# Small-table row selection moved from fp32 to three-part bf16 matmuls, with the table split shared between the scalar and vector engines

A Trainium2 kernel in raw Bass, reviewed for correctness before it was run.

## The reference

~~~python
import numpy as np
import jax
import jax.numpy as jnp
def _softmax(x, axis=-1):
    return jax.nn.softmax(x, axis=axis)
def _gelu(x):
    return jax.nn.gelu(x, approximate=True)
def _silu(x):
    return jax.nn.silu(x)
def _sigmoid(x):
    return jax.nn.sigmoid(x)
def _layernorm(x, axis=-1, eps=1e-05):
    m = jnp.mean(x, axis=axis, keepdims=True)
    v = jnp.var(x, axis=axis, keepdims=True)
    return (x - m) / jnp.sqrt(v + eps)
def _scatter_add(tgt, idx, src, axis=0):
    return tgt.at[idx].add(src)
def _segment_sum(src, seg, n):
    return jax.ops.segment_sum(src, seg, n)
kernel_name = 'mk_dlrm_tower_d1_rec_r8_f0e18f'
def setup_inputs(seed: int=0):
    np.random.seed(seed)
    _w = jnp.asarray
    def _rec_inputs():
        import jax
        import jax.numpy as jnp
        _tk = jax.random.key(seed)
        dense_ctx = jax.random.normal(jax.random.fold_in(_tk, 190), (512, 16), jnp.float32)
        ids = jnp.stack([jax.random.randint(jax.random.fold_in(_tk, 200 + f), (512,), 0, v, jnp.int32) for f, v in enumerate([1250, 125000, 125000, 125000, 12500, 125000, 1000, 1250, 125000, 1000, 1000, 125000, 1250, 1250, 1250, 125000, 1000, 1000, 12500, 125000, 125000, 1250, 1250, 12500, 1250, 12500, 1000, 1000, 1000, 1250, 1250, 125000, 1250, 1250, 12500, 12500, 125000, 125000, 1250, 1000, 125000, 12500, 1000, 12500, 1000, 125000, 12500, 1250, 1250, 12500])], axis=1)
        tbl_0 = 0.05 * jax.random.normal(jax.random.fold_in(_tk, 500 + 0), (1250, 16), jnp.float32)
        tbl_1 = 0.05 * jax.random.normal(jax.random.fold_in(_tk, 500 + 1), (125000, 16), jnp.float32)
        tbl_2 = 0.05 * jax.random.normal(jax.random.fold_in(_tk, 500 + 2), (125000, 16), jnp.float32)
        tbl_3 = 0.05 * jax.random.normal(jax.random.fold_in(_tk, 500 + 3), (125000, 16), jnp.float32)
        tbl_4 = 0.05 * jax.random.normal(jax.random.fold_in(_tk, 500 + 4), (12500, 16), jnp.float32)
        tbl_5 = 0.05 * jax.random.normal(jax.random.fold_in(_tk, 500 + 5), (125000, 16), jnp.float32)
        tbl_6 = 0.05 * jax.random.normal(jax.random.fold_in(_tk, 500 + 6), (1000, 16), jnp.float32)
        tbl_7 = 0.05 * jax.random.normal(jax.random.fold_in(_tk, 500 + 7), (1250, 16), jnp.float32)
        tbl_8 = 0.05 * jax.random.normal(jax.random.fold_in(_tk, 500 + 8), (125000, 16), jnp.float32)
        tbl_9 = 0.05 * jax.random.normal(jax.random.fold_in(_tk, 500 + 9), (1000, 16), jnp.float32)
        tbl_10 = 0.05 * jax.random.normal(jax.random.fold_in(_tk, 500 + 10), (1000, 16), jnp.float32)
        tbl_11 = 0.05 * jax.random.normal(jax.random.fold_in(_tk, 500 + 11), (125000, 16), jnp.float32)
        tbl_12 = 0.05 * jax.random.normal(jax.random.fold_in(_tk, 500 + 12), (1250, 16), jnp.float32)
        tbl_13 = 0.05 * jax.random.normal(jax.random.fold_in(_tk, 500 + 13), (1250, 16), jnp.float32)
        tbl_14 = 0.05 * jax.random.normal(jax.random.fold_in(_tk, 500 + 14), (1250, 16), jnp.float32)
        tbl_15 = 0.05 * jax.random.normal(jax.random.fold_in(_tk, 500 + 15), (125000, 16), jnp.float32)
        tbl_16 = 0.05 * jax.random.normal(jax.random.fold_in(_tk, 500 + 16), (1000, 16), jnp.float32)
        tbl_17 = 0.05 * jax.random.normal(jax.random.fold_in(_tk, 500 + 17), (1000, 16), jnp.float32)
        tbl_18 = 0.05 * jax.random.normal(jax.random.fold_in(_tk, 500 + 18), (12500, 16), jnp.float32)
        tbl_19 = 0.05 * jax.random.normal(jax.random.fold_in(_tk, 500 + 19), (125000, 16), jnp.float32)
        tbl_20 = 0.05 * jax.random.normal(jax.random.fold_in(_tk, 500 + 20), (125000, 16), jnp.float32)
        tbl_21 = 0.05 * jax.random.normal(jax.random.fold_in(_tk, 500 + 21), (1250, 16), jnp.float32)
        tbl_22 = 0.05 * jax.random.normal(jax.random.fold_in(_tk, 500 + 22), (1250, 16), jnp.float32)
        tbl_23 = 0.05 * jax.random.normal(jax.random.fold_in(_tk, 500 + 23), (12500, 16), jnp.float32)
        tbl_24 = 0.05 * jax.random.normal(jax.random.fold_in(_tk, 500 + 24), (1250, 16), jnp.float32)
        tbl_25 = 0.05 * jax.random.normal(jax.random.fold_in(_tk, 500 + 25), (12500, 16), jnp.float32)
        tbl_26 = 0.05 * jax.random.normal(jax.random.fold_in(_tk, 500 + 26), (1000, 16), jnp.float32)
        tbl_27 = 0.05 * jax.random.normal(jax.random.fold_in(_tk, 500 + 27), (1000, 16), jnp.float32)
        tbl_28 = 0.05 * jax.random.normal(jax.random.fold_in(_tk, 500 + 28), (1000, 16), jnp.float32)
        tbl_29 = 0.05 * jax.random.normal(jax.random.fold_in(_tk, 500 + 29), (1250, 16), jnp.float32)
        tbl_30 = 0.05 * jax.random.normal(jax.random.fold_in(_tk, 500 + 30), (1250, 16), jnp.float32)
        tbl_31 = 0.05 * jax.random.normal(jax.random.fold_in(_tk, 500 + 31), (125000, 16), jnp.float32)
        tbl_32 = 0.05 * jax.random.normal(jax.random.fold_in(_tk, 500 + 32), (1250, 16), jnp.float32)
        tbl_33 = 0.05 * jax.random.normal(jax.random.fold_in(_tk, 500 + 33), (1250, 16), jnp.float32)
        tbl_34 = 0.05 * jax.random.normal(jax.random.fold_in(_tk, 500 + 34), (12500, 16), jnp.float32)
        tbl_35 = 0.05 * jax.random.normal(jax.random.fold_in(_tk, 500 + 35), (12500, 16), jnp.float32)
        tbl_36 = 0.05 * jax.random.normal(jax.random.fold_in(_tk, 500 + 36), (125000, 16), jnp.float32)
        tbl_37 = 0.05 * jax.random.normal(jax.random.fold_in(_tk, 500 + 37), (125000, 16), jnp.float32)
        tbl_38 = 0.05 * jax.random.normal(jax.random.fold_in(_tk, 500 + 38), (1250, 16), jnp.float32)
        tbl_39 = 0.05 * jax.random.normal(jax.random.fold_in(_tk, 500 + 39), (1000, 16), jnp.float32)
        tbl_40 = 0.05 * jax.random.normal(jax.random.fold_in(_tk, 500 + 40), (125000, 16), jnp.float32)
        tbl_41 = 0.05 * jax.random.normal(jax.random.fold_in(_tk, 500 + 41), (12500, 16), jnp.float32)
        tbl_42 = 0.05 * jax.random.normal(jax.random.fold_in(_tk, 500 + 42), (1000, 16), jnp.float32)
        tbl_43 = 0.05 * jax.random.normal(jax.random.fold_in(_tk, 500 + 43), (12500, 16), jnp.float32)
        tbl_44 = 0.05 * jax.random.normal(jax.random.fold_in(_tk, 500 + 44), (1000, 16), jnp.float32)
        tbl_45 = 0.05 * jax.random.normal(jax.random.fold_in(_tk, 500 + 45), (125000, 16), jnp.float32)
        tbl_46 = 0.05 * jax.random.normal(jax.random.fold_in(_tk, 500 + 46), (12500, 16), jnp.float32)
        tbl_47 = 0.05 * jax.random.normal(jax.random.fold_in(_tk, 500 + 47), (1250, 16), jnp.float32)
        tbl_48 = 0.05 * jax.random.normal(jax.random.fold_in(_tk, 500 + 48), (1250, 16), jnp.float32)
        tbl_49 = 0.05 * jax.random.normal(jax.random.fold_in(_tk, 500 + 49), (12500, 16), jnp.float32)
        _rk = jax.random.fold_in(_tk, 7)
        W_top1 = 0.0283866 * jax.random.normal(jax.random.fold_in(_tk, 801), (1241, 512), jnp.float32)
        W_top2 = 0.0441942 * jax.random.normal(jax.random.fold_in(_tk, 802), (512, 256), jnp.float32)
        W_top3 = 0.0625 * jax.random.normal(jax.random.fold_in(_tk, 803), (256, 1), jnp.float32)
        b_top1 = jnp.zeros((512,), jnp.float32)
        b_top2 = jnp.zeros((256,), jnp.float32)
        return (dense_ctx, ids, tbl_0, tbl_1, tbl_2, tbl_3, tbl_4, tbl_5, tbl_6, tbl_7, tbl_8, tbl_9, tbl_10, tbl_11, tbl_12, tbl_13, tbl_14, tbl_15, tbl_16, tbl_17, tbl_18, tbl_19, tbl_20, tbl_21, tbl_22, tbl_23, tbl_24, tbl_25, tbl_26, tbl_27, tbl_28, tbl_29, tbl_30, tbl_31, tbl_32, tbl_33, tbl_34, tbl_35, tbl_36, tbl_37, tbl_38, tbl_39, tbl_40, tbl_41, tbl_42, tbl_43, tbl_44, tbl_45, tbl_46, tbl_47, tbl_48, tbl_49, W_top1, b_top1, W_top2, b_top2, W_top3)
    dense_ctx, ids, tbl_0, tbl_1, tbl_2, tbl_3, tbl_4, tbl_5, tbl_6, tbl_7, tbl_8, tbl_9, tbl_10, tbl_11, tbl_12, tbl_13, tbl_14, tbl_15, tbl_16, tbl_17, tbl_18, tbl_19, tbl_20, tbl_21, tbl_22, tbl_23, tbl_24, tbl_25, tbl_26, tbl_27, tbl_28, tbl_29, tbl_30, tbl_31, tbl_32, tbl_33, tbl_34, tbl_35, tbl_36, tbl_37, tbl_38, tbl_39, tbl_40, tbl_41, tbl_42, tbl_43, tbl_44, tbl_45, tbl_46, tbl_47, tbl_48, tbl_49, W_top1, b_top1, W_top2, b_top2, W_top3 = _rec_inputs()
    def _L0_rec_setup():
        import jax, jax.numpy as jnp
        import numpy as np
        _NUM_FIELDS = 50
        _I_IDX, _J_IDX = np.triu_indices(_NUM_FIELDS, k=1)
        key = jax.random.key(seed)
        x = jax.random.normal(key, (2048, _NUM_FIELDS, 16), dtype=jnp.float32)
        return {'x': x}
    _L0_rec_all = _L0_rec_setup()
    _L0_rec_in = {k: v for k, v in _L0_rec_all.items() if k in ()}
    del _L0_rec_all
    return {'dense_ctx': dense_ctx, 'ids': ids, 'tbl_0': tbl_0, 'tbl_1': tbl_1, 'tbl_2': tbl_2, 'tbl_3': tbl_3, 'tbl_4': tbl_4, 'tbl_5': tbl_5, 'tbl_6': tbl_6, 'tbl_7': tbl_7, 'tbl_8': tbl_8, 'tbl_9': tbl_9, 'tbl_10': tbl_10, 'tbl_11': tbl_11, 'tbl_12': tbl_12, 'tbl_13': tbl_13, 'tbl_14': tbl_14, 'tbl_15': tbl_15, 'tbl_16': tbl_16, 'tbl_17': tbl_17, 'tbl_18': tbl_18, 'tbl_19': tbl_19, 'tbl_20': tbl_20, 'tbl_21': tbl_21, 'tbl_22': tbl_22, 'tbl_23': tbl_23, 'tbl_24': tbl_24, 'tbl_25': tbl_25, 'tbl_26': tbl_26, 'tbl_27': tbl_27, 'tbl_28': tbl_28, 'tbl_29': tbl_29, 'tbl_30': tbl_30, 'tbl_31': tbl_31, 'tbl_32': tbl_32, 'tbl_33': tbl_33, 'tbl_34': tbl_34, 'tbl_35': tbl_35, 'tbl_36': tbl_36, 'tbl_37': tbl_37, 'tbl_38': tbl_38, 'tbl_39': tbl_39, 'tbl_40': tbl_40, 'tbl_41': tbl_41, 'tbl_42': tbl_42, 'tbl_43': tbl_43, 'tbl_44': tbl_44, 'tbl_45': tbl_45, 'tbl_46': tbl_46, 'tbl_47': tbl_47, 'tbl_48': tbl_48, 'tbl_49': tbl_49, 'W_top1': W_top1, 'b_top1': b_top1, 'W_top2': W_top2, 'b_top2': b_top2, 'W_top3': W_top3}
def reference(dense_ctx, ids, tbl_0, tbl_1, tbl_2, tbl_3, tbl_4, tbl_5, tbl_6, tbl_7, tbl_8, tbl_9, tbl_10, tbl_11, tbl_12, tbl_13, tbl_14, tbl_15, tbl_16, tbl_17, tbl_18, tbl_19, tbl_20, tbl_21, tbl_22, tbl_23, tbl_24, tbl_25, tbl_26, tbl_27, tbl_28, tbl_29, tbl_30, tbl_31, tbl_32, tbl_33, tbl_34, tbl_35, tbl_36, tbl_37, tbl_38, tbl_39, tbl_40, tbl_41, tbl_42, tbl_43, tbl_44, tbl_45, tbl_46, tbl_47, tbl_48, tbl_49, W_top1, b_top1, W_top2, b_top2, W_top3):
    import jax
    import jax.numpy as jnp
    def _L0_rec_ref(x):
        import jax, jax.numpy as jnp
        import numpy as np
        _NUM_FIELDS = 50
        _I_IDX, _J_IDX = np.triu_indices(_NUM_FIELDS, k=1)
        gram = jnp.einsum('bid,bjd->bij', x, x)
        return gram[:, _I_IDX, _J_IDX]
    e = jnp.stack([tbl_0[ids[:, 0]], tbl_1[ids[:, 1]], tbl_2[ids[:, 2]], tbl_3[ids[:, 3]], tbl_4[ids[:, 4]], tbl_5[ids[:, 5]], tbl_6[ids[:, 6]], tbl_7[ids[:, 7]], tbl_8[ids[:, 8]], tbl_9[ids[:, 9]], tbl_10[ids[:, 10]], tbl_11[ids[:, 11]], tbl_12[ids[:, 12]], tbl_13[ids[:, 13]], tbl_14[ids[:, 14]], tbl_15[ids[:, 15]], tbl_16[ids[:, 16]], tbl_17[ids[:, 17]], tbl_18[ids[:, 18]], tbl_19[ids[:, 19]], tbl_20[ids[:, 20]], tbl_21[ids[:, 21]], tbl_22[ids[:, 22]], tbl_23[ids[:, 23]], tbl_24[ids[:, 24]], tbl_25[ids[:, 25]], tbl_26[ids[:, 26]], tbl_27[ids[:, 27]], tbl_28[ids[:, 28]], tbl_29[ids[:, 29]], tbl_30[ids[:, 30]], tbl_31[ids[:, 31]], tbl_32[ids[:, 32]], tbl_33[ids[:, 33]], tbl_34[ids[:, 34]], tbl_35[ids[:, 35]], tbl_36[ids[:, 36]], tbl_37[ids[:, 37]], tbl_38[ids[:, 38]], tbl_39[ids[:, 39]], tbl_40[ids[:, 40]], tbl_41[ids[:, 41]], tbl_42[ids[:, 42]], tbl_43[ids[:, 43]], tbl_44[ids[:, 44]], tbl_45[ids[:, 45]], tbl_46[ids[:, 46]], tbl_47[ids[:, 47]], tbl_48[ids[:, 48]], tbl_49[ids[:, 49]]], axis=1)
    z = _L0_rec_ref(e)
    z = z.reshape(z.shape[0], -1)
    h = jnp.concatenate([z, dense_ctx], axis=1)
    h = jnp.maximum(h @ W_top1 + b_top1, 0.0)
    h = jnp.maximum(h @ W_top2 + b_top2, 0.0)
    y = h @ W_top3
    return y
_drawn_inputs = setup_inputs
def setup_inputs(seed=0):
    import zlib
    import numpy as np
    out = dict(_drawn_inputs(seed))
    spreads = {'b_top1': (0.0, 0.1), 'b_top2': (0.0, 0.1)}
    factors = {'tbl_0': 5.47,
     'tbl_1': 4.897,
     'tbl_2': 4.37,
     'tbl_3': 4.44,
     'tbl_4': 4.58,
     'tbl_5': 4.837,
     'tbl_6': 4.315,
     'tbl_7': 4.59,
     'tbl_8': 4.895,
     'tbl_9': 4.638,
     'tbl_10': 4.604,
     'tbl_11': 4.541,
     'tbl_12': 4.307,
     'tbl_13': 4.873,
     'tbl_14': 4.717,
     'tbl_15': 4.489,
     'tbl_16': 4.89,
     'tbl_17': 4.095,
     'tbl_18': 4.721,
     'tbl_19': 5.069,
     'tbl_20': 4.494,
     'tbl_21': 4.711,
     'tbl_22': 4.774,
     'tbl_23': 5.031,
     'tbl_24': 4.527,
     'tbl_25': 4.565,
     'tbl_26': 4.634,
     'tbl_27': 5.207,
     'tbl_28': 4.58,
     'tbl_29': 4.836,
     'tbl_30': 4.932,
     'tbl_31': 5.642,
     'tbl_32': 5.038,
     'tbl_33': 4.625,
     'tbl_34': 5.383,
     'tbl_35': 4.492,
     'tbl_36': 4.617,
     'tbl_37': 4.506,
     'tbl_38': 4.659,
     'tbl_39': 4.278,
     'tbl_40': 4.789,
     'tbl_41': 5.145,
     'tbl_42': 4.726,
     'tbl_43': 4.671,
     'tbl_44': 4.854,
     'tbl_45': 4.564,
     'tbl_46': 4.642,
     'tbl_47': 4.179,
     'tbl_48': 4.746,
     'tbl_49': 4.822}
    for name, (base, spread) in spreads.items():
        noise = np.random.default_rng([zlib.crc32(name.encode()), seed]).standard_normal(out[name].shape)
        drawn = base * np.exp(spread * noise) if base else spread * noise
        out[name] = jnp.asarray(drawn.astype(out[name].dtype))
    for name, factor in factors.items():
        out[name] = (out[name] * factor).astype(out[name].dtype)
    return out
~~~

## The kernel before

This version passed the check below.

~~~python
import itertools
from contextlib import ExitStack
import numpy as np
import concourse.bass as bass
from concourse import mybir
P = 128
B = 512
TILES = B // P
F = 50
D = 16
ROWS = [1250, 125000, 125000, 125000, 12500, 125000, 1000, 1250, 125000, 1000, 1000, 125000, 1250,
        1250, 1250, 125000, 1000, 1000, 12500, 125000, 125000, 1250, 1250, 12500, 1250, 12500, 1000,
        1000, 1000, 1250, 1250, 125000, 1250, 1250, 12500, 12500, 125000, 125000, 1250, 1000, 125000,
        12500, 1000, 12500, 1000, 125000, 12500, 1250, 1250, 12500]
R = 10
SMALL = [f for f in range(F) if ROWS[f] <= R * P]
LARGE = [f for f in range(F) if ROWS[f] > R * P]
SLOTS = SMALL + LARGE
NS = len(SMALL)
NL = len(LARGE)
H1 = 512
H2 = 256
Q = 4
QP = P // Q
HALF = QP // 2
SEG = 64
WIDE = F - 1 - QP
CH = WIDE
JU = HALF // 2
UNITS = 2 * (Q // 2)
BC = 4
SC = 3
AHEAD = 3
LAG = 2
LEAD = [0, 5, 5, 6]
NBC = -(-NS // BC)
NSC = -(-NS // SC)
ROUND = 1.5 * 2 ** 23
TABLE_PARTS = [(0, 2 * SC), (2 * SC, 5 * SC), (5 * SC, NS)]
def field_groups(size):
    return [(a, min(a + size, NS)) for a in range(0, NS, size)]
def broadcasts_sent(n):
    if n == 0:
        return 0
    t, u = divmod(n - 1, NSC)
    return min(NBC * TILES, NBC * t + -(-field_groups(SC)[u][1] // BC) + AHEAD)
def selections_sent(t, u):
    return min(NSC * TILES, NSC * (t + 2) + NSC * (u + 1) // UNITS)
def build_tower(nc, ids, ids_t, ctx_t, small, w1, w2, b2, w3, ident_in, iota_in, out, *tables):
    f32 = mybir.dt.float32
    bf16 = mybir.dt.bfloat16
    i32 = mybir.dt.int32
    ALU = mybir.AluOpType
    ACT = mybir.ActivationFunctionType
    AX = mybir.AxisListType
    ctx = ExitStack()
    with ctx:
        def sb(name, shape, dt=f32):
            return ctx.enter_context(nc.sbuf_tensor(name, shape, dt))
        def ps(name, shape):
            return ctx.enter_context(nc.psum_tensor(name, shape, f32))
        def sem(name):
            return ctx.enter_context(nc.semaphore(name))
        ids_sb = sb("ids_sb", [P, TILES, F], i32)
        ids_t_sb = sb("ids_t_sb", [NS, B], i32)
        ident = sb("ident", [P, P])
        iota = sb("iota", [P, 2 + R])
        table = sb("table", [P, NS, R * D])
        w1_sb = sb("w1_sb", [P, CH, H1])
        w2_sb = sb("w2_sb", [P, H1 // P, H2])
        b2_sb = sb("b2_sb", [1, H2])
        w3_sb = sb("w3_sb", [P, H2])
        select = sb("select", [NS, NS, P], bf16)
        quot_f = sb("quot_f", [NS, B])
        quot_t = sb("quot_t", [NS, B], bf16)
        quot = sb("quot", [P, TILES, NS])
        rem = sb("rem", [P, TILES, NS])
        mask = sb("mask", [P, TILES, NS, R])
        onehot = sb("onehot", [P, 2, NS, P])
        square = sb("square", [P, BC * P])
        picked = sb("picked", [P, 3, SC, D, R])
        zeros = sb("zeros", [P, D])
        emb = sb("emb", [P, TILES, F, 2 * D])
        cols = sb("cols", [P, 2, QP, F])
        z = sb("z", [P, 2, CH, P])
        ones = sb("ones", [1, P])
        h1 = sb("h1", [P, H1])
        h1t = sb("h1t", [P, H1 // P, P])
        h2w = sb("h2w", [P, H2])
        y = sb("y", [P, TILES])
        gram = ps("gram", [P, Q, 512])
        p1 = ps("p1", [P, H1])
        pt = ps("pt", [P, H1 // P, P])
        psm = ps("psm", [P, 2, 512])
        ids_loaded = sem("ids_loaded")
        ids_t_loaded = sem("ids_t_loaded")
        consts_loaded = sem("consts_loaded")
        tables_loaded = [sem(f"tables_loaded{n}") for n in range(len(TABLE_PARTS))]
        w1_loaded = sem("w1_loaded")
        w2_loaded = sem("w2_loaded")
        ctx_loaded = [sem(f"ctx_loaded{i}") for i in range(2)]
        gathered = [sem(f"gathered{t}") for t in range(TILES)]
        select_ready = sem("select_ready")
        quot_ready = sem("quot_ready")
        z_cleared = sem("z_cleared")
        bcast_made = sem("bcast_made")
        bcast_used = sem("bcast_used")
        onehot_ready = sem("onehot_ready")
        rows_made = sem("rows_made")
        rows_used = sem("rows_used")
        folded = sem("folded")
        zeros_ready = sem("zeros_ready")
        padded = sem("padded")
        z_padded = sem("z_padded")
        cols_ready = sem("cols_ready")
        gram_made = sem("gram_made")
        z_low = sem("z_low")
        z_high = sem("z_high")
        z_used = sem("z_used")
        h1_ready = sem("h1_ready")
        h1t_made = sem("h1t_made")
        h1t_ready = sem("h1t_ready")
        p2_made = sem("p2_made")
        p2_used = sem("p2_used")
        y_ready = sem("y_ready")
        stored = sem("stored")
        act_step = sem("act_step")
        dve_step = sem("dve_step")
        block = ctx.enter_context(nc.Block())
        sums = [p1[:], psm[:, 1, :]]
        pt_flat = pt[:].rearrange("p k b -> p (k b)")
        def copy_unit(copy, t, u, h):
            r, qp = divmod(u, Q // 2)
            base = SEG * h
            zt = z[:, t % 2, :, :].rearrange("p c (q j) -> p q j c", q=Q)
            j0 = HALF * h + JU * r
            q = slice(2 * qp, 2 * qp + 2)
            g = gram[:, q, 0:JU * (F - 1)].rearrange("p q (j y) -> p q j y", j=JU)
            copy(zt[0:F, q, j0:j0 + JU, 0:WIDE], g[base:base + F, :, :, QP:QP + WIDE])
            copy(zt[SEG:SEG + QP, q, j0:j0 + JU, 0:QP // 2], g[base:base + QP, :, :, 0:QP:2])
            return copy(zt[SEG + QP:P, q, j0:j0 + JU, 0:QP // 2], g[base:base + QP, :, :, 1:QP:2])
        @block.sync
        def _(sp):
            sp.dma_start(ids_sb[:], ids).then_inc(ids_loaded, 16)
            sp.dma_start(ids_t_sb[:], ids_t).then_inc(ids_t_loaded, 16)
            sp.dma_start(iota[:], iota_in).then_inc(consts_loaded, 16)
            sp.dma_start(ident[:], ident_in).then_inc(consts_loaded, 16)
            for n, (a, b) in enumerate(TABLE_PARTS):
                sp.dma_start(table[:, a:b, :], small.rearrange("p (s c) -> p s c", s=NS)[:, a:b, :]
                             ).then_inc(tables_loaded[n], 16)
            sp.dma_start(w1_sb[:], w1.rearrange("p (c n) -> p c n", c=CH)).then_inc(w1_loaded, 16)
            sp.dma_start(w2_sb[:], w2.rearrange("(k p) n -> p k n", p=P)).then_inc(w2_loaded, 16)
            sp.dma_start(b2_sb[:], b2).then_inc(w2_loaded, 16)
            sp.dma_start(w3_sb[:], w3.to_broadcast([P, H2])).then_inc(w2_loaded, 16)
            sp.wait_ge(z_cleared, 1)
            for t in range(TILES):
                if t >= 2:
                    sp.wait_ge(z_used, t - 1)
                sp.dma_start(z[SEG:SEG + D, t % 2, CH - 1, :], ctx_t[:, t, :]).then_inc(ctx_loaded[t % 2], 16)
            sp.wait_ge(y_ready, TILES)
            sp.dma_start(out.rearrange("(p t) o -> p (t o)", t=TILES), y[:]).then_inc(stored, 16)
            sp.wait_ge(stored, 16)
        @block.gpsimd
        def _(pool):
            pool.wait_ge(ids_loaded, 16)
            for t in range(TILES):
                for s in range(NS, F):
                    nc.gpsimd.indirect_dma_start(
                        emb[:, t, s, 0:D], None, tables[s - NS],
                        bass.IndirectOffsetOnAxis(ap=ids_sb[:, t, s:s + 1], axis=0),
                    ).then_inc(gathered[t], 16)
        @block.scalar
        def _(act):
            act.wait_ge(consts_loaded, 32)
            nc.scalar.activation(select[:], ident[0:NS, 0:NS].unsqueeze(2).to_broadcast([NS, NS, P]),
                                 ACT.Copy).then_inc(select_ready, 1)
            def onehots(t):
                groups = field_groups(BC)
                for u, (a, b) in enumerate(groups):
                    n = NBC * t + u
                    act.wait_ge(bcast_made, n + 1)
                    if n >= 1:
                        act.wait_ge(onehot_ready, n)
                    nc.scalar.activation(square[:, 0:(b - a) * P], pt_flat[:, 0:(b - a) * P], ACT.Square,
                                         bias=iota[:, 1 + R:2 + R]).then_inc(bcast_used, 1)
                    if t >= 2 and u == 0:
                        act.wait_ge(rows_made, NSC * (t - 1))
                    act.wait_ge(bcast_used, n + 1)
                    nc.scalar.activation(onehot[:, t % 2, a:b, :],
                                         square[:, 0:(b - a) * P].rearrange("p (f b) -> p f b", b=P),
                                         ACT.Relu, bias=1.0, scale=-1.0).then_inc(onehot_ready, 1)
                    yield
            def pad(t):
                nc.scalar.copy(emb[:, t, :, D:], zeros[:].unsqueeze(1).to_broadcast([P, F, D])).then_inc(padded, 1)
            def clear(n):
                zb, c0 = n % 2, CH // 2 * (n // 2)
                c1 = CH if n // 2 else CH // 2
                nc.scalar.copy(z[QP:SEG, zb, c0:c1, :], zeros[QP:SEG].unsqueeze(1).to_broadcast([QP, (c1 - c0) * P // D, D])
                               ).then_inc(z_padded, 1)
            def hidden(t):
                act.wait_ge(z_used, t + 1)
                if t >= 1:
                    act.wait_ge(h1t_made, t)
                nc.scalar.activation(h1[:], sums[t % 2], ACT.Relu).then_inc(h1_ready, 1)
                act.wait_ge(h1t_made, t + 1)
                if t >= 1:
                    act.wait_ge(p2_made, t)
                nc.scalar.copy(h1t[:], pt[:]).then_inc(h1t_ready, 1)
            units = itertools.chain.from_iterable(onehots(t) for t in range(TILES))
            act.wait_ge(zeros_ready, 1)
            for n in range(broadcasts_sent(2 * NSC)):
                next(units)
                if n >= NBC - 1 and n % 2 == 0 and (n - NBC + 1) // 2 < TILES:
                    pad((n - NBC + 1) // 2)
                elif n >= NBC and n % 2:
                    clear((n - NBC) // 2)
            for t in range(TILES):
                if t >= 2:
                    hidden(t - 2)
                act.wait_ge(z_padded, 4)
                for u in range(UNITS):
                    before = selections_sent(t, u - 1) if u else selections_sent(t - 1, UNITS - 1)
                    for _ in range(broadcasts_sent(selections_sent(t, u)) - broadcasts_sent(before)):
                        next(units)
                    act.wait_ge(gram_made, UNITS * t + u + 1)
                    copy_unit(nc.scalar.copy, t, u, 0).then_inc(z_low, 1)
            hidden(TILES - 2)
            hidden(TILES - 1)
        @block.vector
        def _(dve):
            steps = [0]
            def step(ins):
                steps[0] += 1
                ins.then_inc(dve_step, 1)
                dve.wait_ge(dve_step, steps[0])
            nc.vector.memset(zeros[:], 0.0).then_inc(zeros_ready, 1)
            nc.vector.memset(ones[:], 1.0)
            step(nc.vector.memset(z[SEG:P, :, CH - 1, :], 0.0))
            nc.vector.memset(z[SEG + QP:SEG + QP + 1, :, CH - 1, :], 1.0).then_inc(z_cleared, 1)
            dve.wait_ge(ids_t_loaded, 16)
            step(nc.vector.tensor_scalar(quot_f[:], ids_t_sb[:], -(R - 1) / 2, 1.0 / R, ALU.add, ALU.mult))
            nc.vector.tensor_scalar(quot_t[:], quot_f[:], ROUND, -ROUND, ALU.add, ALU.add).then_inc(quot_ready, 1)
            dve.wait_ge(ids_loaded, 16)
            step(nc.vector.tensor_scalar(quot[:], ids_sb[:, :, 0:NS], -(R - 1) / 2, 1.0 / R, ALU.add, ALU.mult))
            step(nc.vector.tensor_scalar(quot[:], quot[:], ROUND, -ROUND, ALU.add, ALU.add))
            step(nc.vector.scalar_tensor_tensor(rem[:], quot[:], -float(R), ids_sb[:, :, 0:NS],
                                                ALU.mult, ALU.add))
            dve.wait_ge(consts_loaded, 32)
            for t in range(TILES):
                ins = nc.vector.tensor_tensor(mask[:, t], rem[:, t].unsqueeze(2).to_broadcast([P, NS, R]),
                                              iota[:, 1:1 + R].unsqueeze(1).to_broadcast([P, NS, R]),
                                              ALU.is_equal)
            step(ins)
            def fold(t, u):
                m = NSC * t + u
                a, b = field_groups(SC)[u]
                dve.wait_ge(rows_used, m + 1)
                nc.vector.tensor_reduce(emb[:, t, a:b, 0:D], picked[:, m % 3, 0:b - a], AX.X,
                                        ALU.add).then_inc(folded, 1)
            def small_tables(t):
                groups = field_groups(SC)
                for u in range(NSC):
                    m = NSC * t + u
                    a, b = groups[u]
                    k = b - a
                    dve.wait_ge(rows_made, m + 1)
                    if m >= 3:
                        dve.wait_ge(folded, m - 2)
                    nc.vector.tensor_tensor(picked[:, m % 3, 0:k],
                                            psm[:, m % 2, 0:k * R * D].rearrange("p (f r d) -> p f d r", r=R, d=D),
                                            mask[:, t, a:b, :].unsqueeze(2).to_broadcast([P, k, D, R]),
                                            ALU.mult).then_inc(rows_used, 1)
                    if u >= 1:
                        fold(t, u - 1)
                    yield
                fold(t, NSC - 1)
            def columns(t, a, b):
                return nc.vector.transpose(cols[:, t % 2, :, a:b].rearrange("p j s -> p s j"), emb[:, t, a:b, :])
            def last_layer(t):
                if t == 0:
                    dve.wait_ge(w2_loaded, 48)
                dve.wait_ge(p2_made, t + 1)
                nc.vector.scalar_tensor_tensor(h2w[:], psm[:, 0, 0:H2], 0.0, w3_sb[:], ALU.max, ALU.mult,
                                               accum_out=y[:, t:t + 1]).then_inc(y_ready, 1)
            def all_columns(t):
                dve.wait_ge(folded, NSC * (t + 1))
                dve.wait_ge(padded, t + 1)
                columns(t, 0, NS)
                dve.wait_ge(gathered[t], 16 * NL)
                columns(t, NS, F).then_inc(cols_ready, 1)
            for _ in small_tables(0):
                pass
            for u, _ in enumerate(small_tables(1)):
                if u == NSC - 4:
                    all_columns(0)
            for t in range(TILES):
                small = small_tables(t + 2) if t + 2 < TILES else iter(())
                if t >= 2:
                    dve.wait_ge(gram_made, UNITS * (t - 1))
                if t >= 1:
                    all_columns(t)
                if t >= 2:
                    last_layer(t - 2)
                dve.wait_ge(z_padded, 4)
                for u in range(UNITS):
                    for _ in range(NSC * (u + 1) // UNITS - NSC * u // UNITS):
                        next(small, None)
                    dve.wait_ge(gram_made, UNITS * t + u + 1)
                    copy_unit(nc.vector.tensor_copy, t, u, 1).then_inc(z_high, 1)
                for _ in small:
                    pass
            last_layer(TILES - 2)
            last_layer(TILES - 1)
        @block.tensor
        def _(pe):
            def broadcast_steps():
                for n in range(NBC * TILES):
                    t = n // NBC
                    a, b = field_groups(BC)[n % NBC]
                    if n >= 1:
                        pe.wait_ge(bcast_used, n)
                    for f in range(a, b):
                        ins = nc.tensor.matmul(pt[:, f - a, :], select[:, f, :], quot_t[:, P * t:P * (t + 1)],
                                               start=True, stop=True)
                    ins.then_inc(bcast_made, 1)
                    yield
            broadcasts = broadcast_steps()
            def small_steps(t):
                for u, (a, b) in enumerate(field_groups(SC)):
                    m = NSC * t + u
                    for _ in range(broadcasts_sent(m + 1) - broadcasts_sent(m)):
                        next(broadcasts)
                    if m >= 2:
                        pe.wait_ge(rows_used, m - 1)
                    pe.wait_ge(onehot_ready, NBC * t + -(-b // BC))
                    for n, part in enumerate(TABLE_PARTS):
                        if t == 0 and a == part[0]:
                            pe.wait_ge(tables_loaded[n], 16)
                    for f in range(a, b):
                        k = ROWS[SLOTS[f]] // R
                        ins = nc.tensor.matmul(psm[:, m % 2, (f - a) * R * D:(f - a + 1) * R * D],
                                               onehot[0:k, t % 2, f, :], table[0:k, f, :],
                                               start=True, stop=True)
                    ins.then_inc(rows_made, 1)
                    yield
            def first_layer(t):
                pe.wait_ge(z_low, UNITS * (t + 1))
                pe.wait_ge(z_high, UNITS * (t + 1))
                pe.wait_ge(ctx_loaded[t % 2], 16 * (t // 2 + 1))
                if t == 0:
                    pe.wait_ge(w1_loaded, 16)
                elif t == 1:
                    pe.wait_ge(rows_used, NSC * TILES)
                else:
                    pe.wait_ge(h1_ready, t - 1)
                for c in range(CH):
                    ins = nc.tensor.matmul(sums[t % 2], z[:, t % 2, c, :], w1_sb[:, c, :],
                                           start=(c == 0), stop=(c == CH - 1))
                    if c == CH - 1:
                        ins.then_inc(z_used, 1)
                    yield
            def transpose_hidden(t):
                pe.wait_ge(h1_ready, t + 1)
                if t >= 1:
                    pe.wait_ge(h1t_ready, t)
                else:
                    pe.wait_ge(bcast_used, NBC * TILES)
                for k in range(H1 // P):
                    ins = nc.tensor.transpose(pt[:, k, :], h1[:, P * k:P * (k + 1)], ident[:])
                ins.then_inc(h1t_made, 1)
            def second_layer(t):
                if t == 0:
                    pe.wait_ge(w2_loaded, 48)
                    pe.wait_ge(rows_used, NSC * TILES)
                else:
                    pe.wait_ge(y_ready, t)
                nc.tensor.matmul(psm[:, 0, 0:H2], ones[:], b2_sb[:], start=True, stop=False)
                pe.wait_ge(h1t_ready, t + 1)
                for k in range(H1 // P):
                    ins = nc.tensor.matmul(psm[:, 0, 0:H2], h1t[:, k, :], w2_sb[:, k, :],
                                           start=False, stop=(k == H1 // P - 1))
                ins.then_inc(p2_made, 1)
            def gram_products(t):
                pe.wait_ge(cols_ready, t + 1)
                for u in range(UNITS):
                    r, qp = divmod(u, Q // 2)
                    if UNITS * t + u >= 2:
                        pe.wait_ge(z_low, UNITS * t + u - 1)
                        pe.wait_ge(z_high, UNITS * t + u - 1)
                    for jj in range(JU):
                        j = JU * r + jj
                        for h in range(2):
                            for q in (2 * qp, 2 * qp + 1):
                                side = (h + q) % 2
                                e = cols[QP * q:QP * q + D, t % 2, HALF * side + j, :]
                                ins = nc.tensor.matmul(
                                    gram[SEG * side:SEG * side + F, q, jj * (F - 1):(jj + 1) * (F - 1)],
                                    e, e[:, 1:F], start=True, stop=True)
                            if jj == JU - 1 and h == 1:
                                ins.then_inc(gram_made, 1)
                            yield
            GROUPS = UNITS * JU * 2
            def share(steps, n, g):
                for _ in range(n * (g + 1) // GROUPS - n * g // GROUPS):
                    next(steps, None)
            pe.wait_ge(select_ready, 1)
            pe.wait_ge(quot_ready, 1)
            pe.wait_ge(consts_loaded, 32)
            pe.wait_ge(z_cleared, 1)
            for t in range(2):
                for _ in small_steps(t):
                    pass
            layers = [first_layer(t) for t in range(TILES)]
            for t in range(TILES):
                small = small_steps(t + 2) if t + 2 < TILES else iter(())
                layer = layers[t - 1] if t >= 1 else iter(())
                for _ in range(LEAD[t]):
                    next(layer)
                for g, _ in enumerate(gram_products(t)):
                    if t >= 2 and g == 1:
                        transpose_hidden(t - 2)
                    if t >= 2 and g == 9:
                        second_layer(t - 2)
                    share(small, NSC, g)
                    share(layer, CH - LEAD[t] - LAG, g)
                for _ in layer:
                    pass
            last = layers[TILES - 1]
            next(last)
            next(last)
            transpose_hidden(TILES - 2)
            next(last)
            next(last)
            second_layer(TILES - 2)
            for _ in last:
                pass
            transpose_hidden(TILES - 1)
            second_layer(TILES - 1)
def pair_index(i, j):
    return i * (2 * F - i - 1) // 2 + j - i - 1
def weight_rows():
    pairs = F * (F - 1) // 2
    bias, zero = pairs + D, pairs + D + 1
    rows = np.full((P, CH), zero)
    for yy in range(1, F):
        c, p0 = (yy - QP - 1, 0) if yy > QP else ((yy - 1) // 2, SEG + QP * ((yy - 1) % 2))
        for i in range(yy):
            a, b = sorted((SLOTS[i], SLOTS[yy]))
            rows[p0 + i, c] = pair_index(a, b)
    rows[SEG:SEG + D, CH - 1] = pairs + np.arange(D)
    rows[SEG + QP, CH - 1] = bias
    return rows
def kernel(**inputs):
    import concourse.bacc as bacc
    from concourse.bass_utils import run_bass_kernel_spmd
    a = {k: np.asarray(v) for k, v in inputs.items()}
    w1 = np.concatenate([a["W_top1"], a["b_top1"][None], np.zeros((1, H1), np.float32)])
    ids = a["ids"][:, SLOTS]
    packed = [np.concatenate([a[f"tbl_{f}"].reshape(-1, R * D),
                              np.zeros((P - ROWS[f] // R, R * D), np.float32)]) for f in SMALL]
    arrays = {
        "ids": ids.reshape(P, TILES * F),
        "ids_t": ids[:, :NS].reshape(P, TILES, NS).transpose(2, 1, 0).reshape(NS, B),
        "ctx_t": a["dense_ctx"].reshape(P, TILES, D).transpose(2, 1, 0),
        "small": np.stack(packed, 1).reshape(P, NS * R * D),
        "w1": w1[weight_rows()].reshape(P, CH * H1),
        "w2": a["W_top2"],
        "b2": a["b_top2"][None],
        "w3": a["W_top3"].reshape(1, H2),
        "ident": np.eye(P, dtype=np.float32),
        "iota": np.concatenate([np.arange(P)[:, None], np.tile(np.arange(R), (P, 1)), -np.arange(P)[:, None]], 1).astype(np.float32),
    }
    arrays = {f"in_{name}": np.ascontiguousarray(x) for name, x in arrays.items()}
    nc = bacc.Bacc("TRN2", target_bir_lowering=False, num_devices=1)
    args = []
    for name, x in arrays.items():
        args.append(nc.dram_tensor(name, x.shape, mybir.dt.from_np(x.dtype), kind="ExternalInput").ap())
    out = nc.dram_tensor("y_out", (B, 1), mybir.dt.float32, kind="ExternalOutput").ap()
    tabs = []
    for f in LARGE:
        arrays[f"tbl_{f}"] = x = np.ascontiguousarray(a[f"tbl_{f}"])
        tabs.append(nc.dram_tensor(f"tbl_{f}", x.shape, mybir.dt.from_np(x.dtype), kind="ExternalInput").ap())
    args[0] = args[0].rearrange("p (t f) -> p t f", t=TILES)
    build_tower(nc, *args, out, *tabs)
    return run_bass_kernel_spmd(nc, [arrays], core_ids=[0]).results[0]["y_out"]
~~~

## The change

The selection of small-table rows by one-hot matmul is moved from fp32 operands to bf16. Each fp32 table is split into three bf16 parts (high, middle, low), and three matmuls accumulated in PSUM restore nearly the full fp32 value. The scalar engine rounds the high and middle parts while the vector engine forms the remainders. The tables now load in four pieces: two are split before the main loop, and the other two are split between the first one-hot units so that the selections can start early.

~~~diff
--- before.py
+++ after.py
@@ -35,9 +35,10 @@
 LEAD = [0, 5, 5, 6]
 NBC = -(-NS // BC)
 NSC = -(-NS // SC)
 ROUND = 1.5 * 2 ** 23
-TABLE_PARTS = [(0, 2 * SC), (2 * SC, 5 * SC), (5 * SC, NS)]
+TABLE_PARTS = [(0, SC), (SC, 3 * SC), (3 * SC, 6 * SC), (6 * SC, NS)]
+EARLY = 2
 def field_groups(size):
     return [(a, min(a + size, NS)) for a in range(0, NS, size)]
 def broadcasts_sent(n):
     if n == 0:
@@ -65,8 +66,9 @@
         ids_t_sb = sb("ids_t_sb", [NS, B], i32)
         ident = sb("ident", [P, P])
         iota = sb("iota", [P, 2 + R])
         table = sb("table", [P, NS, R * D])
+        table_bf = sb("table_bf", [P, 3, NS, R * D], bf16)
         w1_sb = sb("w1_sb", [P, CH, H1])
         w2_sb = sb("w2_sb", [P, H1 // P, H2])
         b2_sb = sb("b2_sb", [1, H2])
         w3_sb = sb("w3_sb", [P, H2])
@@ -75,9 +77,9 @@
         quot_t = sb("quot_t", [NS, B], bf16)
         quot = sb("quot", [P, TILES, NS])
         rem = sb("rem", [P, TILES, NS])
         mask = sb("mask", [P, TILES, NS, R])
-        onehot = sb("onehot", [P, 2, NS, P])
+        onehot = sb("onehot", [P, 2, NS, P], bf16)
         square = sb("square", [P, BC * P])
         picked = sb("picked", [P, 3, SC, D, R])
         zeros = sb("zeros", [P, D])
         emb = sb("emb", [P, TILES, F, 2 * D])
@@ -95,8 +97,12 @@
         ids_loaded = sem("ids_loaded")
         ids_t_loaded = sem("ids_t_loaded")
         consts_loaded = sem("consts_loaded")
         tables_loaded = [sem(f"tables_loaded{n}") for n in range(len(TABLE_PARTS))]
+        high_ready = sem("high_ready")
+        rest_ready = sem("rest_ready")
+        middle_ready = sem("middle_ready")
+        low_ready = sem("low_ready")
         w1_loaded = sem("w1_loaded")
         w2_loaded = sem("w2_loaded")
         ctx_loaded = [sem(f"ctx_loaded{i}") for i in range(2)]
         gathered = [sem(f"gathered{t}") for t in range(TILES)]
@@ -189,8 +195,14 @@
                     nc.scalar.activation(onehot[:, t % 2, a:b, :],
                                          square[:, 0:(b - a) * P].rearrange("p (f b) -> p f b", b=P),
                                          ACT.Relu, bias=1.0, scale=-1.0).then_inc(onehot_ready, 1)
                     yield
+            def split(n):
+                a, b = TABLE_PARTS[n]
+                act.wait_ge(tables_loaded[n], 16)
+                nc.scalar.copy(table_bf[:, 0, a:b, :], table[:, a:b, :]).then_inc(high_ready, 1)
+                act.wait_ge(rest_ready, n + 1)
+                nc.scalar.copy(table_bf[:, 1, a:b, :], table[:, a:b, :]).then_inc(middle_ready, 1)
             def pad(t):
                 nc.scalar.copy(emb[:, t, :, D:], zeros[:].unsqueeze(1).to_broadcast([P, F, D])).then_inc(padded, 1)
             def clear(n):
                 zb, c0 = n % 2, CH // 2 * (n // 2)
@@ -207,10 +219,14 @@
                     act.wait_ge(p2_made, t)
                 nc.scalar.copy(h1t[:], pt[:]).then_inc(h1t_ready, 1)
             units = itertools.chain.from_iterable(onehots(t) for t in range(TILES))
             act.wait_ge(zeros_ready, 1)
+            for n in range(EARLY):
+                split(n)
             for n in range(broadcasts_sent(2 * NSC)):
                 next(units)
+                if EARLY + n < len(TABLE_PARTS):
+                    split(EARLY + n)
                 if n >= NBC - 1 and n % 2 == 0 and (n - NBC + 1) // 2 < TILES:
                     pad((n - NBC + 1) // 2)
                 elif n >= NBC and n % 2:
                     clear((n - NBC) // 2)
@@ -236,8 +252,16 @@
             nc.vector.memset(zeros[:], 0.0).then_inc(zeros_ready, 1)
             nc.vector.memset(ones[:], 1.0)
             step(nc.vector.memset(z[SEG:P, :, CH - 1, :], 0.0))
             nc.vector.memset(z[SEG + QP:SEG + QP + 1, :, CH - 1, :], 1.0).then_inc(z_cleared, 1)
+            def split(n):
+                a, b = TABLE_PARTS[n]
+                dve.wait_ge(high_ready, n + 1)
+                nc.vector.tensor_tensor(table[:, a:b, :], table[:, a:b, :], table_bf[:, 0, a:b, :],
+                                        ALU.subtract).then_inc(rest_ready, 1)
+                dve.wait_ge(middle_ready, n + 1)
+                nc.vector.tensor_tensor(table_bf[:, 2, a:b, :], table[:, a:b, :], table_bf[:, 1, a:b, :],
+                                        ALU.subtract).then_inc(low_ready, 1)
             dve.wait_ge(ids_t_loaded, 16)
             step(nc.vector.tensor_scalar(quot_f[:], ids_t_sb[:], -(R - 1) / 2, 1.0 / R, ALU.add, ALU.mult))
             nc.vector.tensor_scalar(quot_t[:], quot_f[:], ROUND, -ROUND, ALU.add, ALU.add).then_inc(quot_ready, 1)
             dve.wait_ge(ids_loaded, 16)
@@ -245,8 +269,10 @@
             step(nc.vector.tensor_scalar(quot[:], quot[:], ROUND, -ROUND, ALU.add, ALU.add))
             step(nc.vector.scalar_tensor_tensor(rem[:], quot[:], -float(R), ids_sb[:, :, 0:NS],
                                                 ALU.mult, ALU.add))
             dve.wait_ge(consts_loaded, 32)
+            for n in range(EARLY):
+                split(n)
             for t in range(TILES):
                 ins = nc.vector.tensor_tensor(mask[:, t], rem[:, t].unsqueeze(2).to_broadcast([P, NS, R]),
                                               iota[:, 1:1 + R].unsqueeze(1).to_broadcast([P, NS, R]),
                                               ALU.is_equal)
@@ -287,10 +313,11 @@
                 dve.wait_ge(padded, t + 1)
                 columns(t, 0, NS)
                 dve.wait_ge(gathered[t], 16 * NL)
                 columns(t, NS, F).then_inc(cols_ready, 1)
-            for _ in small_tables(0):
-                pass
+            for u, _ in enumerate(small_tables(0)):
+                if EARLY + u < len(TABLE_PARTS):
+                    split(EARLY + u)
             for u, _ in enumerate(small_tables(1)):
                 if u == NSC - 4:
                     all_columns(0)
             for t in range(TILES):
@@ -332,16 +359,17 @@
                         next(broadcasts)
                     if m >= 2:
                         pe.wait_ge(rows_used, m - 1)
                     pe.wait_ge(onehot_ready, NBC * t + -(-b // BC))
-                    for n, part in enumerate(TABLE_PARTS):
-                        if t == 0 and a == part[0]:
-                            pe.wait_ge(tables_loaded[n], 16)
+                    for n, piece in enumerate(TABLE_PARTS):
+                        if t == 0 and a == piece[0]:
+                            pe.wait_ge(low_ready, n + 1)
                     for f in range(a, b):
                         k = ROWS[SLOTS[f]] // R
-                        ins = nc.tensor.matmul(psm[:, m % 2, (f - a) * R * D:(f - a + 1) * R * D],
-                                               onehot[0:k, t % 2, f, :], table[0:k, f, :],
-                                               start=True, stop=True)
+                        for part in range(3):
+                            ins = nc.tensor.matmul(psm[:, m % 2, (f - a) * R * D:(f - a + 1) * R * D],
+                                                   onehot[0:k, t % 2, f, :], table_bf[0:k, part, f, :],
+                                                   start=(part == 0), stop=(part == 2))
                     ins.then_inc(rows_made, 1)
                     yield
             def first_layer(t):
                 pe.wait_ge(z_low, UNITS * (t + 1))
~~~

## The check

The check is the build for the chip, then a run in the instruction-level simulator with its race detector on. The run must end, and the outputs must be finite and agree with the reference within bounds. The ways it can end:

A. it passes
B. a data race: two accesses to the same memory (SBUF, PSUM or DRAM) that nothing orders, a PSUM bank conflict among them
C. a semaphore race: a wait that different increments can meet, or an increment or clear that is not ordered with a wait and can change what the wait sees
D. deadlock or hang: instructions wait on each other for ever, whether the build finds the cycle, the simulator stops, or the run times out
E. NaN or inf turns up in an output or on the way
F. wrong values: finite, but they differ from the reference by more than the check allows
G. a read of memory that was never written or still holds another tile's data, or an access out of bounds
H. the build refuses the kernel: no space, an operand or instruction that the hardware rules do not allow, or a check of the builder such as low-precision accumulation
I. the chip stops the program with an error

## The review, before the run

**Order between the engines (greatest risk).** The split is a two-way handshake. The scalar engine makes the high part, then blocks on `act.wait_ge(rest_ready, n + 1)`. The vector engine raises `rest_ready` only inside its own `split(n)`. With four `TABLE_PARTS` and `EARLY = 2`, pieces 0 and 1 are split up front on both engines, and pieces 2 and 3 are interleaved with other work. The placements have to agree with each other and with the tensor engine.

Constants: NS = 26, NBC = 7, NSC = 9, AHEAD = 3.

- Pieces 0 and 1: ACT reaches them after `zeros_ready`, and DVE after `consts_loaded`. Neither depends on PE. `quot_ready` and `select_ready` come earlier in their streams. These finish with `rest_ready` = 2, `middle_ready` = 2 and `low_ready` = 2.
- ACT: after `next(units)` for n = 0 it runs `split(EARLY + n)` = `split(2)`. At that point `bcast_used` = 1. It copies the high part and waits for `rest_ready` ≥ 3. Unit 1 is behind this wait.
- DVE: `split(2)` follows the first yield of `small_tables(0)`, so it sits behind `dve.wait_ge(rows_made, m + 1)` with m = 0, that is `rows_made` ≥ 1.
- PE: before the first selection, `small_steps(0)` emits `broadcasts_sent(1) - broadcasts_sent(0)` broadcasts. `broadcasts_sent(1)` = ceil(3/4) + 3 = 4. Broadcast n waits with `pe.wait_ge(bcast_used, n)`. Broadcast 1 passes on `bcast_used` = 1. Broadcast 2 needs `bcast_used` ≥ 2, which only ACT's unit 1 can give.

So ACT waits for DVE's third `rest_ready`, DVE waits for PE's first `rows_made`, and PE waits for ACT's second `bcast_used`. No other instruction increments any of the three. Each engine's stream runs in order, so nothing can step round its wait. The cycle does not depend on timing. With `AHEAD` = 3, `split(2)` on ACT would have to come after unit 2, or DVE's `split(2)` and `split(3)` before its first `rows_made` wait. This is the place that deserves the least trust.

**Split data hazards.** ACT reads `table` only after `tables_loaded[n]`. DVE overwrites it in place after `high_ready`. ACT rereads it after `rest_ready`, and DVE rereads it after `middle_ready`, which also covers DVE's own earlier write. PE waits for `low_ready`, which follows both ACT parts through DVE's waits. This is safe.

**Semaphore counts.** Each of the four new semaphores has one producing engine and four in-order increments, with waits at n + 1. No other increment can meet them.

**Piece boundaries.** The pieces are (0,3), (3,9), (9,18) and (18,26). Every start is a start of an SC group, so `a == piece[0]` fires for each piece. The loop variable renamed to `piece` does not clash with the inner `part`.

**PSUM accumulation.** Each field runs parts 0, 1 and 2 back to back with `start=(part == 0)`. By the Trainium skill's "PSUM — Partial Sum Buffer", a starting matmul clears the bank's written bits but not its data. Earlier fields in the bank are already complete, so their sums survive. Every output covers 128 partitions and 480 of 512 columns at most.

**Numerics.** The one-hot values 0 and 1 are exact in bf16. Three 8-bit significands cover fp32's 24 bits, and both subtractions are in fp32. The error is negligible.

**Operands and space.** Both matmul operands are bf16. `table_bf` adds 24,960 bytes per partition and the bf16 `onehot` gives back 13,312. The total is about 183 KB, under the usable SBUF. The PSUM layout is unchanged at eight banks.

**Uninitialised reads.** All 128 rows of `table` are loaded, with host zero padding, so the full-height copies read defined data. Each matmul reads rows `0:k`.

Chances: A 3%, B 1%, C 1%, D 92%, E 0.5%, F 1%, G 0.5%, H 1%, I 0%.

Forecast: D.

## The result

The version deadlocked.

~~~text
DeadlockException: Deadlock detected!
simulate(): machine quiescent with 31 timeline(s) still parked — deadlock:
  core 0 I-2160: parked on SemWait { wait: SyncWait { sync_type: semaphore, id: 96, ant_name: Some("barrier_Pool_Activation_PE_DVE_SP_gather"), wait_mode: sem_ge_imm, wait_value: Some(4), wait_reg: None }, receive_overhead_ns: 8 }
  core 0 I-385: parked on SemWait { wait: SyncWait { sync_type: semaphore, id: 108, ant_name: Some("rest_ready"), wait_mode: sem_ge_imm, wait_value: Some(3), wait_reg: None }, receive_overhead_ns: 8 }
  core 0 I-387: parked on DeviceAcquire { device: Engine { engine: Activation, component: WAIT_STAGE }, role: OTHER, parts: DeviceParts { mask: 65535, mode: 0 } }
  core 0 I-659: parked on SemWait { wait: SyncWait { sync_type: semaphore, id: 125, ant_name: Some("rows_made"), wait_mode: sem_ge_imm, wait_value: Some(1), wait_reg: None }, receive_overhead_ns: 7 }
  core 0 I-661: parked on DeviceAcquire { device: Engine { engine: DVE, component: WAIT_STAGE }, role: OTHER, parts: DeviceParts { mask: 65535, mode: 0 } }
  core 0 I-663: parked on DeviceAcquire { device: Engine { engine: DVE, component: WAIT_STAGE }, role: OTHER, parts: DeviceParts { mask: 65535, mode: 0 } }
  core 0 I-665: parked on DeviceAcquire { device: Engine { engine: DVE, component: WAIT_STAGE }, role: OTHER, parts: DeviceParts { mask: 65535, mode: 0 } }
  core 0 I-667: parked on DeviceAcquire { device: Engine { engine: DVE, component: WAIT_STAGE }, role: OTHER, parts: DeviceParts { mask: 65535, mode: 0 } }
  core 0 I-669: parked on DeviceAcquire { device: Engine { engine: DVE, component: WAIT_STAGE }, role: OTHER, parts: DeviceParts { mask: 65535, mode: 0 } }
  core 0 I-671: parked on DeviceAcquire { device: Engine { engine: DVE, component: WAIT_STAGE }, role: OTHER, parts: DeviceParts { mask: 65535, mode: 0 } }
  core 0 I-673: parked on DeviceAcquire { device: Engine { engine: DVE, component: WAIT_STAGE }, role: OTHER, parts: DeviceParts { mask: 65535, mode: 0 } }
  core 0 I-675: parked on DeviceAcquire { device: Engine { engine: DVE, component: WAIT_STAGE }, role: OTHER, parts: DeviceParts { mask: 65535, mode: 0 } }
  core 0 I-68: parked on SemWait { wait: SyncWait { sync_type: semaphore, id: 135, ant_name: Some("z_used"), wait_mode: sem_ge_imm, wait_value: Some(1), wait_reg: None }, receive_overhead_ns: 0 }
  core 0 I-958: parked on DeviceAcquire { device: Engine { engine: PE, component: WAIT_STAGE }, role: OTHER, parts: DeviceParts { mask: 65535, mode: 0 } }
[cut]
~~~

## The repair

A later version passed the same check. Against the failing version:

~~~diff
--- before.py
+++ after.py
@@ -224,8 +224,8 @@
                 split(n)
             for n in range(broadcasts_sent(2 * NSC)):
                 next(units)
-                if EARLY + n < len(TABLE_PARTS):
-                    split(EARLY + n)
+                if n >= AHEAD and EARLY + n - AHEAD < len(TABLE_PARTS):
+                    split(EARLY + n - AHEAD)
                 if n >= NBC - 1 and n % 2 == 0 and (n - NBC + 1) // 2 < TILES:
                     pad((n - NBC + 1) // 2)
                 elif n >= NBC and n % 2:
~~~

## Why

**The fault.** The change adds a handshake between the scalar engine (ACT) and the vector engine (DVE). It places the third piece's handshake at two points that cannot both be reached. On ACT, `split(EARLY + n)` follows `next(units)`, so `split(2)` runs right after one-hot unit 0. On DVE, `split(EARLY + u)` is in the body of `for u, _ in enumerate(small_tables(0)):`, so `split(2)` runs after that generator's first yield. That yield stands behind `dve.wait_ge(rows_made, m + 1)` with m = 0.

**Code order on each engine.** NS = 26, NBC = 7, NSC = 9 and `AHEAD` = 3.

- ACT: splits 0 and 1, then unit 0 (`bcast_used` becomes 1, `onehot_ready` becomes 1). Then comes `split(2)`: the high copy, then `act.wait_ge(rest_ready, n + 1)`, which asks for 3. Unit 1, which would raise `bcast_used` to 2, comes after this wait.
- DVE: splits 0 and 1 (`rest_ready` becomes 2), the masks, then the wait for `rows_made` ≥ 1. The third `rest_ready` increment comes after this wait.
- PE: `broadcasts_sent(1)` = 1 + 3 = 4, so four broadcasts precede the first selection. Broadcast n ≥ 1 runs `pe.wait_ge(bcast_used, n)`. Broadcast 1 passes on the value 1, and broadcast 2 needs 2. The first `rows_made` increment comes after all four.

ACT therefore waits for DVE, DVE for PE, and PE for ACT. No engine but DVE increments `rest_ready`, none but PE `rows_made` and none but ACT `bcast_used`, and each engine's stream runs in order, so timing cannot open the ring.

**The tool's message.** It shows two sides directly: I-385 is parked on `rest_ready` with value 3, and I-659 on `rows_made` with value 1. The PE side shows only as I-958, parked on the PE wait stage. The list is cut, so the wait for `bcast_used` ≥ 2 is derived from the code and not read from the message. The `z_used` ≥ 1 wait matches the sync engine's `sp.wait_ge(z_used, t - 1)` at t = 2. It is a consequence, because no first layer ever runs.

**The repair.** Only the ACT placement changes: `if n >= AHEAD and EARLY + n - AHEAD < len(TABLE_PARTS):` puts `split(2)` after unit 3 and `split(3)` after unit 4.

- By the end of unit 3, `bcast_used` is 4. Broadcasts 2 and 3 need 2 and 3, so all four go out. The first selection also needs `onehot_ready` ≥ 1 and `low_ready` ≥ 1, and both are met. `rows_made` becomes 1, and DVE reaches its `split(2)`.
- For `split(3)`, `broadcasts_sent(2)` = 5. Broadcast 4 needs `bcast_used` ≥ 4, which unit 3 gave. `rows_made` can reach 2 and DVE reaches its own `split(3)`, while ACT needs from PE only broadcast 4 to finish unit 4.
- PE first needs pieces 2 and 3 at selection groups 3 and 6 (a = 9 and a = 18), so the later placement closes no new ring there.

This is a cure: the order of waits becomes acyclic, and the later version passed the check. Every changed line of the repair belongs to this one move. By the same count, delaying by two units would also suffice (not run), since broadcast 3 needs only `bcast_used` ≥ 3, which unit 2 gives, and for `split(3)`, then after unit 3, broadcast 4 needs `bcast_used` ≥ 4, which unit 3 gives. A delay of one unit would still lock at broadcast 3 (not run). Moving DVE's `split(2)` and `split(3)` ahead of its first `rows_made` wait would also open the ring (not run).

**Not settled.** The failing run stopped before any output, so it says nothing about the numerics of the three-part split. The unchanged split code passed with the later version.

## On a chip

The kernel would hang on a chip too, because the three waits form a ring that no increment can satisfy at any speed. This rests on the code and on the Trainium skill's "Debugging Trainium Hangs", which names an unsatisfiable set of semaphore waits as a cause of kernel-level hangs; no chip run is shown.

## The review in hindsight

The forecast and the cause were both right. The step that decided it was writing out where `split(2)` sits on ACT and on DVE, then evaluating `broadcasts_sent(1)` = 4 and asking which `bcast_used` value each of those broadcasts needs. That gave the ring "ACT waits for DVE's third `rest_ready`, DVE waits for PE's first `rows_made`, and PE waits for ACT's second `bcast_used`". The simulator shows the first two waits with the values predicted, 3 and 1; the printed part of its list does not show which semaphore PE waits on.

The review's remedy, that ACT's `split(2)` "would have to come after unit 2", agrees with the count. The repair goes one unit later, after unit 3, and passed. The sections on data hazards, semaphore counts, piece boundaries, PSUM accumulation and space are consistent with the later version passing with that code unchanged.

## What to carry to other kernels

When a two-way handshake is inserted into loops on two engines, write down for each trip which waits precede it on each engine, and include the third engine that paces both loops. Where a producer runs ahead and each of its steps waits for the one before to be used, as here with `AHEAD` broadcasts beyond the one its first result uses, check that at least that many units are consumed before the consumer blocks on anything behind that result. Evaluate the run-ahead formula with real numbers for each trip that carries a handshake: on the first trip four broadcasts here need three units consumed, and the failing placement allowed one.
